# Four-layer graph network with propagation, multi-head attention, polynomial and neighbour convolutions

A Trainium2 kernel in raw Bass, and a series of changes to it. Each change is traced through the code, then its result is given.

The kernel runs four graph layers over 16 graphs of 512 nodes and 64 features, with a row normalisation after each layer. Layers 0, 2 and 3 project feature columns on TensorE and multiply by the adjacency, with operands split into F16 high and low parts and partial results in PSUM banks. Layer 1 is attention: `attention` gives every compute engine the same sequence of slots, and each operation runs a fixed lag behind the slot number, so four engines work on different tiles and heads at once. One SBUF tensor, `arena`, holds most working buffers in two overlapping layouts, and small rings such as TS, PR, PH and CH are reused. Named semaphores that count tiles or units order the engines' work, and each operation waits, directly or through an earlier wait, both for its inputs and for the last reader of the slot that it overwrites.

## The inputs

The reference program's inputs, by name, type and shape:

~~~text
x: float32 [16, 512, 64]
adj: float32 [512, 512]
L0_gnn_net_params: float32 [8192]
L1_gnn_Wh: float32 [8, 64, 128]
L1_gnn_bh: float32 [8, 128]
L1_gnn_W_out: float32 [1024, 64]
L1_gnn_b_out: float32 [64]
L2_gnn_weight: float32 [320, 64]
L2_gnn_bias: float32 [64]
L3_gnn_weight_self: float32 [64, 64]
L3_gnn_weight_neighbor: float32 [64, 64]
L3_gnn_bias: float32 [64]
~~~

## The kernel

This version passes the check below.

~~~python
from contextlib import ExitStack
import concourse.bass as bass
from concourse import mybir
ALU = mybir.AluOpType
ACT = mybir.ActivationFunctionType
F32 = mybir.dt.float32
F16 = mybir.dt.float16
BF16 = mybir.dt.bfloat16
AX = mybir.AxisListType.X
P = 128
B = 16
N = 512
F = 64
NB = N // P
H = 8
D = 128
PAIRS = B // 2
COLS = B * F
EPS = 1e-5
SLOPE = 0.01
NEG = -1e16
S_SCALE = 2.0 ** -6
P_SCALE = 2.0 ** 12
H_SCALE = 2.0 ** -3
Q_SCALE = 2.0 ** -4
ARENA = 38912
SEMAPHORES = """
    ld_adj ld_x ld_w ld_b stored
    zeroed consts bd_sum bd_ready wo wd adjx
    at_ps at_hi at_lo wt_ps wt_sb g_ps g_hi g_lo
    xt_ps xt_sb proj_ps q_hi q_done f_done am_ps am_ev xb q1_hi q1_lo
    r_ready mean_sum mean_neg cen sq var_sum var_eps sd rs x_ready
    xd xvh xvl pt_ps xhh xll
    y_ps y_hi y_lo s_ps s_max s_neg s_exp s_rec s_norm t_ps p_hi p_lo
    av_ps u_sb o_ps bhs c_small c_sb c_hi c_lo h2_ps h2_sb
    hc pm_cols pm_rows xh2 xl2 xv2h xv2l no_ps g2 lr
"""
L_SCORE = 4
L_EXP = 5
L_NORM = 6
L_TR = 8
U_PROJ = 0
U_AV = 13
U_EVAC = 14
U_OUT = 15
U_CAT = 16
U_SPLIT = 17
U_H2 = 19
U_H2E = 20
TAIL = 24
T_RING = 4
P_RING = 8
V_RING = 8
HEAD_SLOTS = NB * H
def build(nc, x, adj, net, wh, bh, w_out, b_out, w2, b2, w_self, w_nb, b3, out):
    with ExitStack() as ctx:
        def sb(name, shape, dt):
            return ctx.enter_context(nc.sbuf_tensor(name, shape, dt))
        X = sb("X", [P, NB, COLS], F32)
        ADJX = sb("ADJX", [P, NB, N], F32)
        MASK = sb("MASK", [P, NB, N], BF16)
        ATh = sb("ATh", [P, NB, N], F16)
        ATl = sb("ATl", [P, NB, N], F16)
        BD = sb("BD", [P, 7, P], F32)
        ident = sb("ident", [P, P], F32)
        identb = sb("identb", [P, P], BF16)
        II = sb("II", [P, P], F32)
        IIs = sb("IIs", [P, F], F32)
        bout = sb("bout", [P, F], F32)
        bias2 = sb("bias2", [P, F], F32)
        bias3 = sb("bias3", [P, F], F32)
        bhT = sb("bhT", [P, H], F32)
        bhS = sb("bhS", [P, H], F32)
        GS = sb("GS", [P, H, P], F16)
        Wd = sb("Wd", [P, H, D], F32)
        WO = sb("WO", [P, H, P], F16)
        stat = sb("stat", [P, 2, 8, B], F32)
        mx = sb("mx", [P, V_RING], F32)
        negm = sb("negm", [P, V_RING], F32)
        rsum = sb("rsum", [P, V_RING], F32)
        rinv = sb("rinv", [P, V_RING], F32)
        arena = sb("arena", [P, ARENA], F32)
        top = [0]
        def part(words, dt=F32):
            a = arena[:, top[0]:top[0] + words]
            top[0] += words
            assert top[0] <= ARENA, top[0]
            return a if dt == F32 else a.bitcast(dt)
        ADJ = part(NB * N).rearrange("p (i m) -> p i m", i=NB)
        WRAW = part(9 * F).rearrange("p (k f) -> p k f", k=9)
        WH2 = part(H * D).rearrange("p (h d) -> p h d", h=H)
        WT = part(H * P).rearrange("p (h d) -> p h d", h=H)
        WOR = part(H * F).rearrange("p (h d) -> p h d", h=H)
        tmpw = part(2 * F).rearrange("p (k f) -> p k f", k=2)
        Qh = part(NB * COLS, F16).rearrange("p (s j c) -> p s j c", s=2, j=NB)
        Ql = part(NB * COLS, F16).rearrange("p (s j c) -> p s j c", s=2, j=NB)
        XT = part(2 * N).rearrange("p (e n) -> p e n", e=2)
        Z = part(NB * COLS).rearrange("p (i c) -> p i c", i=NB)
        F1 = Z
        XB = part(NB * COLS).rearrange("p (i c) -> p i c", i=NB)
        EV = part(2 * COLS).rearrange("p (e c) -> p e c", e=2)
        R = part(2 * COLS).rearrange("p (e c) -> p e c", e=2)
        CEN = part(2 * COLS).rearrange("p (e c) -> p e c", e=2)
        SQ = part(COLS)
        top[0] = 0
        XHH = part(B * N // 2, F16).rearrange("p (b n) -> p b n", b=B)
        G2 = arena[:, 0:NB * COLS].rearrange("p (i c) -> p i c", i=NB)
        XLL = part(B * N // 2, F16).rearrange("p (b n) -> p b n", b=B)
        XV = part(B * N // 2, F16).rearrange("p (b j c) -> p b j c", b=B, j=NB)
        PH = part(N * NB, F16).rearrange("p (e j n) -> p e j n", e=2, j=NB)
        PL = part(N * NB, F16).rearrange("p (e j n) -> p e j n", e=2, j=NB)
        H2S = part(B * N).rearrange("p (b n) -> p b n", b=B)
        PR = part(P_RING * N).rearrange("p (r m) -> p r m", r=P_RING)
        TS = part(T_RING * N).rearrange("p (r m) -> p r m", r=T_RING)
        US = part(2 * N).rearrange("p (e n) -> p e n", e=2)
        CS = part(N)
        C32 = part(N)
        CH = part(N, F16).rearrange("p (e n) -> p e n", e=2)
        CL = part(N, F16).rearrange("p (e n) -> p e n", e=2)
        YS = part(N, F16).rearrange("p (e n) -> p e n", e=2)
        XD = part(2 * N).rearrange("p (e i c) -> p e i c", e=2, i=NB)
        HC = part(2 * N).rearrange("p (e n) -> p e n", e=2)
        XHH2 = part(N, F16).rearrange("p (e n) -> p e n", e=2)
        XLL2 = part(N, F16).rearrange("p (e n) -> p e n", e=2)
        PS = ctx.enter_context(nc.psum_tensor("PS", [P, 8, N], F32))
        bS = [PS[:, 0, :], PS[:, 1, :]]
        bT = [PS[:, 2, :], PS[:, 3, :]]
        bU, bO, bH, bY = PS[:, 4, :], PS[:, 5, :], PS[:, 6, :], PS[:, 7, :]
        S = {name: ctx.enter_context(nc.semaphore(name)) for name in SEMAPHORES.split()}
        def wait(eng, name, value):
            if isinstance(value, int) and value <= 0:
                return
            eng.wait_ge(S[name], value)
            if eng is nc.gpsimd and not isinstance(value, int):
                eng.nop(nofuse=True)
        block = ctx.enter_context(nc.Block())
        class At:
            def __init__(self, phase, it):
                self.heads = phase == "heads"
                self.it = it
                self.base = HEAD_SLOTS * it if self.heads else 2 * NB * it + HEAD_SLOTS * B
                self.ubase = H * it if self.heads else 2 * it + H * B
            def graph(self, u):
                return self.it + u // H if self.heads else 2 * self.it + u
        def slot(s, at, tile_ops, unit_ops, low, high):
            for op, lag in unit_ops:
                if (s - lag) % NB == 0 and low <= s - lag < high:
                    op(at, (s - lag) // NB)
            for op, lag in tile_ops:
                if low <= s - lag < high:
                    op(at, s - lag)
        def attention(eng, tile_ops, head_ops, out_ops):
            far = 1 << 20
            for s in range(HEAD_SLOTS):
                slot(s, At("heads", 0), tile_ops, head_ops, 0, far)
            with eng.Fori(1, B) as it:
                for s in range(HEAD_SLOTS):
                    slot(s, At("heads", it), tile_ops, head_ops, -far, far)
            for s in range(TAIL):
                slot(s, At("heads", B), tile_ops, head_ops, -far, 0)
                slot(s, At("out", 0), tile_ops, out_ops, 0, far)
            with eng.Fori(TAIL // (2 * NB), B // 2) as it:
                for s in range(2 * NB):
                    slot(s, At("out", it), tile_ops, out_ops, -far, far)
            for s in range(TAIL):
                slot(s, At("out", B // 2), tile_ops, out_ops, -far, 0)
        @block.sync
        def _(sp):
            sp.dma_start(ADJ, adj.rearrange("(i p) m -> p i m", p=P)).then_inc(S["ld_adj"], 16)
            for i in range(NB):
                sp.dma_start(X[:, i, :].rearrange("p (b f) -> p b f", b=B),
                             x.rearrange("b (i p) f -> i p b f", p=P)[i]).then_inc(S["ld_x"], 16)
            for half in (0, 1):
                rows = slice(F * half, F * half + F)
                sp.dma_start(WRAW[rows, 0:2, :], net.rearrange("(l f g) -> f l g", f=F, g=F)).then_inc(S["ld_w"], 16)
                sp.dma_start(WRAW[rows, 2:7, :], w2.rearrange("(k f) o -> f k o", f=F)).then_inc(S["ld_w"], 16)
                sp.dma_start(WRAW[rows, 7, :], w_self).then_inc(S["ld_w"], 16)
                sp.dma_start(WRAW[rows, 8, :], w_nb).then_inc(S["ld_w"], 16)
                sp.dma_start(WH2[rows, :, :], wh.rearrange("h c d -> c h d")).then_inc(S["ld_w"], 16)
            sp.dma_start(WOR, w_out.rearrange("(h d) o -> d h o", d=D)).then_inc(S["ld_w"], 16)
            sp.dma_start(bhT[:, :], bh.rearrange("h d -> d h"), allow_slow_non_contiguous=True).then_inc(S["ld_b"], 16)
            for dst, src in ((bout, b_out), (bias2, b2), (bias3, b3)):
                sp.dma_start(dst[:, :], src.rearrange("(a f) -> a f", a=1).broadcast_to([P, F])).then_inc(S["ld_b"], 16)
            for i in range(NB):
                sp.wait_ge(S["x_ready"], 3 * NB + i + 1)
                sp.dma_start(out.rearrange("b (i p) f -> i p b f", p=P)[i],
                             X[:, i, :].rearrange("p (b f) -> p b f", b=B)).then_inc(S["stored"], 16)
            sp.wait_ge(S["stored"], 16 * NB)
        LD_W = 11 * 16
        LD_B = 4 * 16
        PROJ = [[0], [1], [2, 3, 4], [6, 5]]
        FB = [[6, 7], [0, 1]]
        A_OF_P = [0, 1, 2, 4]
        QSET = [0, 1, 0, 1, 0]
        HALF = COLS // 2
        def cols(p):
            return slice(P * p, P * p + P)
        def halfc(c):
            return slice(HALF * c, HALF * c + HALF)
        def blocks(bank):
            return PS[:, bank, :].rearrange("p (i c) -> p i c", i=NB)
        def groups(ap):
            return ap.rearrange("p (b f) -> p b f", b=B)
        @block.gpsimd
        def _(pool):
            pool.memset(ident[:, :], 0.0).then_inc(S["zeroed"], 1)
            pool.memset(II[:, :], 0.0).then_inc(S["zeroed"], 1)
            pool.memset(BD[:, :, :], 0.0).then_inc(S["zeroed"], 1)
            pool.wait_ge(S["zeroed"], 3)
            pool.affine_select(out=ident[:, :], in_=ident[:, :], compare_op=ALU.not_equal, fill=1.0,
                               base=0, pattern=[[-1, P]], channel_multiplier=1).then_inc(S["consts"], 1)
            for k, base in enumerate((0, F, -F)):
                pool.wait_ge(S["consts"], 1 + k)
                pool.affine_select(out=II[:, :], in_=II[:, :], compare_op=ALU.not_equal, fill=1.0,
                                   base=base, pattern=[[-1, P]], channel_multiplier=1).then_inc(S["consts"], 1)
            pool.wait_ge(S["consts"], 4)
            pool.tensor_copy(identb[:, :], ident[:, :]).then_inc(S["consts"], 1)
            pool.tensor_scalar(IIs[:, :], II[:, 0:F], 1.0 / (P_SCALE * H_SCALE), None, ALU.mult).then_inc(S["consts"], 1)
            pool.wait_ge(S["ld_w"], LD_W)
            pool.tensor_scalar(WOR, WOR, H_SCALE, None, ALU.mult).then_inc(S["wo"], 1)
            pool.wait_ge(S["wo"], 1)
            pool.tensor_copy(WO[:, :, 0:F], WOR).then_inc(S["wo"], 1)
            pool.wait_ge(S["wo"], 2)
            pool.tensor_tensor(WO[:, :, F:P], WOR, WO[:, :, 0:F], ALU.subtract).then_inc(S["wo"], 1)
            pool.tensor_scalar(Wd[:, :, :], WH2, 1.0 / P_SCALE, None, ALU.mult).then_inc(S["wd"], 1)
            def centre(ln):
                for i in range(NB):
                    n = NB * ln + i
                    pool.wait_ge(S["mean_sum"], n + 1)
                    pool.tensor_scalar(stat[:, i % 2, 1, :], stat[:, i % 2, 0, :], -1.0 / F, None, ALU.mult)\
                        .then_inc(S["mean_neg"], 1)
                    pool.wait_ge(S["mean_neg"], n + 1)
                    wait(pool, "x_ready", n - 1)
                    pool.tensor_tensor(groups(CEN[:, i % 2, :]), groups(R[:, i % 2, :]),
                                       stat[:, i % 2, 1, :].unsqueeze(2).broadcast_to([P, B, F]), ALU.add)\
                        .then_inc(S["cen"], 1)
            centre(0)
            pool.wait_ge(S["x_ready"], NB)
            def prep(q):
                for e in (0, 1):
                    b = 2 * q + e
                    src = X[:, :, :].rearrange("p i (b f) -> p b i f", b=B)[:, b]
                    wait(pool, "pt_ps", b - 1)
                    for half in (0, 1):
                        pool.tensor_copy(XD[:, e, :, F * half:F * half + F], src).then_inc(S["xd"], 1)
                    wait(pool, "xd", 2 * b + 2)
                    pool.tensor_copy(XV[:, b, :, 0:F], XD[:, e, :, 0:F]).then_inc(S["xvh"], 1)
                    wait(pool, "xvh", b + 1)
                    pool.tensor_tensor(XV[:, b, :, F:P], XD[:, e, :, 0:F], XV[:, b, :, 0:F], ALU.subtract)\
                        .then_inc(S["xvl"], 1)
            prep(0)
            with pool.Fori(1, PAIRS) as q:
                prep(q)
            def negate(at, l):
                k = at.base + l
                wait(pool, "s_exp", k - V_RING + 1)
                wait(pool, "s_max", k + 1)
                r = l % V_RING
                pool.tensor_scalar(negm[:, r:r + 1], mx[:, r:r + 1], -1.0, None, ALU.mult).then_inc(S["s_neg"], 1)
            def norm(at, l):
                wait(pool, "s_rec", at.base + l + 1)
                r = l % V_RING
                pool.tensor_scalar(PR[:, l % P_RING, :], PR[:, l % P_RING, :], rinv[:, r:r + 1], P_SCALE,
                                   ALU.mult, ALU.mult).then_inc(S["s_norm"], 1)
            def split_cat(at, u):
                g = at.ubase + u
                wait(pool, "h2_ps", g - 1)
                wait(pool, "c_sb", g + 1)
                pool.tensor_copy(CH[:, u % 2, :], C32).then_inc(S["c_hi"], 1)
                wait(pool, "c_hi", g + 1)
                pool.tensor_tensor(CL[:, u % 2, :], C32, CH[:, u % 2, :], ALU.subtract).then_inc(S["c_lo"], 1)
            def fetch_h2(at, u):
                b = at.graph(u)
                wait(pool, "h2_sb", b + 1)
                wait(pool, "pm_rows", b - 1)
                pool.tensor_copy(HC[:, u % 2, :], H2S[:, b, :]).then_inc(S["hc"], 1)
            attention(pool, [(negate, L_SCORE), (norm, L_NORM)], [(split_cat, U_SPLIT)],
                      [(fetch_h2, U_PROJ)])
            centre(1)
            for s, bias in ((2, bias2), (3, bias3)):
                pool.wait_ge(S["ld_b"], LD_B)
                pool.wait_ge(S["x_ready"], NB * s)
                for i in range(NB):
                    pool.tensor_tensor(groups(XB[:, i, :]), groups(X[:, i, :]),
                                       bias[:, :].unsqueeze(1).broadcast_to([P, B, F]), ALU.add).then_inc(S["xb"], 1)
                centre(s)
        @block.scalar
        def _(act):
            for j in range(NB):
                act.wait_ge(S["at_ps"], j + 1)
                act.activation(ATh[:, j, :], PS[:, j, :], ACT.Copy).then_inc(S["at_hi"], 1)
            for q in range(2):
                act.wait_ge(S["wt_ps"], q + 1)
                act.activation(WT[:, 4 * q:4 * q + 4, :], blocks(4 + q), ACT.Copy).then_inc(S["wt_sb"], 1)
            for q in range(2):
                act.wait_ge(S["g_ps"], q + 1)
                act.activation(GS[:, 4 * q:4 * q + 4, :], blocks(6 + q), ACT.Copy, scale=S_SCALE).then_inc(S["g_hi"], 1)
            def p_stage(s):
                def take_xt(p):
                    n = PAIRS * s + p
                    act.wait_ge(S["xt_ps"], n + 1)
                    wait(act, "proj_ps", n - 1)
                    act.activation(XT[:, n % 2, :], PS[:, 2 + n % 2, :], ACT.Copy).then_inc(S["xt_sb"], 1)
                take_xt(0)
                for p in range(PAIRS):
                    n = PAIRS * s + p
                    if p + 1 < PAIRS:
                        take_xt(p + 1)
                    act.wait_ge(S["proj_ps"], n + 1)
                    act.activation(Qh[:, QSET[A_OF_P[s]], :, cols(p)], blocks(4 + n % 2), ACT.Copy).then_inc(S["q_hi"], 1)
            def spread(ln, before):
                for i in range(NB + 1):
                    if i < NB:
                        before(i)
                    if i:
                        n = NB * ln + i - 1
                        e = (i - 1) % 2
                        act.wait_ge(S["cen"], n + 1)
                        wait(act, "var_sum", n)
                        act.activation(SQ, CEN[:, e, :], ACT.Square).then_inc(S["sq"], 1)
                        act.wait_ge(S["var_eps"], n + 1)
                        act.activation(stat[:, e, 4, :], stat[:, e, 3, :], ACT.Sqrt).then_inc(S["sd"], 1)
            p_stage(0)
            for i in range(NB):
                for c in (0, 1):
                    act.wait_ge(S["am_ps"], 2 * i + c + 1)
                    act.activation(Z[:, i, halfc(c)], PS[:, c, :], ACT.Relu, scale=1.0 / Q_SCALE).then_inc(S["am_ev"], 1)
            p_stage(1)
            def relu_out(i):
                wait(act, "r_ready", i - 1)
                for c in (0, 1):
                    act.wait_ge(S["am_ps"], 8 + 2 * i + c + 1)
                    act.activation(EV[:, i % 2, halfc(c)], PS[:, c, :], ACT.Relu, scale=1.0 / Q_SCALE).then_inc(S["am_ev"], 1)
            spread(0, relu_out)
            def prep(q):
                for e in (0, 1):
                    wait(act, "pt_ps", 2 * q + e + 1)
                    act.activation(XHH[:, 2 * q + e, :], PS[:, 2 + e, :], ACT.Copy).then_inc(S["xhh"], 1)
            prep(0)
            with act.Fori(1, PAIRS) as q:
                prep(q)
            act.wait_ge(S["ld_b"], LD_B)
            act.activation(bhS[:, :], bhT[:, :], ACT.Copy, scale=SLOPE).then_inc(S["bhs"], 1)
            act.wait_ge(S["bhs"], 1)
            def exps(at, l):
                k = at.base + l
                wait(act, "t_ps", k - P_RING + 1)
                wait(act, "s_rec", k - V_RING + 1)
                wait(act, "s_neg", k + 1)
                r = l % V_RING
                act.activation(PR[:, l % P_RING, :], TS[:, l % T_RING, :], ACT.Exp, bias=negm[:, r:r + 1],
                               accum_out=rsum[:, r:r + 1]).then_inc(S["s_exp"], 1)
            def probs_high(at, l):
                k = at.base + l
                u, i = l // NB, l % NB
                wait(act, "av_ps", at.ubase + u - 1)
                wait(act, "t_ps", k + 1)
                act.activation(PH[:, u % 2, :, P * i:P * i + P], blocks(2 + l % 2), ACT.Copy).then_inc(S["p_hi"], 1)
            def left_high(at, u):
                g = at.ubase + u
                wait(act, "s_ps", at.base + NB * (u - 1))
                wait(act, "y_ps", g + 1)
                act.activation(YS[:, u % 2, :], bY, ACT.Copy).then_inc(S["y_hi"], 1)
            def cat_small(at, u):
                g = at.ubase + u
                h = u % H
                wait(act, "c_sb", g)
                wait(act, "o_ps", g + 1)
                act.activation(CS, bO, ACT.Identity, bias=bhS[:, h:h + 1], scale=SLOPE).then_inc(S["c_small"], 1)
            def keep_h2(at, u):
                if u % H == H - 1:
                    b = at.graph(u)
                    wait(act, "h2_ps", at.ubase + u + 1)
                    act.activation(H2S[:, b, :], bH, ACT.Copy).then_inc(S["h2_sb"], 1)
            def h2_high(at, u):
                b = at.graph(u)
                wait(act, "s_ps", at.base + NB * (u - 1))
                wait(act, "pm_cols", b + 1)
                act.activation(YS[:, u % 2, :], bY, ACT.Copy).then_inc(S["y_hi"], 1)
                act.activation(XHH2[:, u % 2, :], bY, ACT.Copy).then_inc(S["xh2"], 1)
            def h2_rows_high(at, u):
                b = at.graph(u)
                wait(act, "av_ps", H * b + H)
                wait(act, "pm_rows", b + 1)
                act.activation(XV[:, b, :, 0:F], blocks(7)[:, :, 0:F], ACT.Copy).then_inc(S["xv2h"], 1)
            attention(act, [(probs_high, L_TR), (exps, L_EXP)],
                      [(left_high, U_PROJ + 1), (cat_small, U_CAT), (keep_h2, U_H2E)],
                      [(h2_high, U_PROJ + 2), (h2_rows_high, U_PROJ + 4)])
            spread(1, lambda i: None)
            p_stage(2)
            for i in range(NB):
                act.wait_ge(S["am_ev"], 16 + 2 * i + 2)
                act.activation(Qh[:, 1, i, :], F1[:, i, :], ACT.Copy, scale=Q_SCALE).then_inc(S["q1_hi"], 1)
            spread(2, lambda i: None)
            p_stage(3)
            spread(3, lambda i: None)
        @block.vector
        def _(dve):
            dve.wait_ge(S["ld_adj"], 16)
            dve.tensor_scalar(MASK[:, :, :], ADJ, 0.0, NEG * S_SCALE, ALU.is_equal, ALU.mult).then_inc(S["adjx"], 1)
            dve.scalar_tensor_tensor(ADJX[:, :, :], ADJ, 0.0, ADJ, ALU.is_equal, ALU.add).then_inc(S["adjx"], 1)
            dve.wait_ge(S["adjx"], 2)
            dve.tensor_scalar(ADJX[:, :, :], ADJX[:, :, :], 1.0 / S_SCALE, None, ALU.mult).then_inc(S["adjx"], 1)
            dve.wait_ge(S["ld_w"], LD_W)
            dve.wait_ge(S["zeroed"], 3)
            dve.tensor_tensor(tmpw[:, 0, :], WRAW[:, 4, :], WRAW[:, 6, :], ALU.add).then_inc(S["bd_sum"], 1)
            dve.tensor_tensor(tmpw[:, 1, :], WRAW[:, 3, :], WRAW[:, 5, :], ALU.add).then_inc(S["bd_sum"], 1)
            dve.wait_ge(S["bd_sum"], 2)
            for half in (0, 1):
                r = slice(F * half, F * half + F)
                for k, src, scale in ((0, WRAW[r, 0, :], Q_SCALE), (1, WRAW[r, 1, :], Q_SCALE),
                                      (2, tmpw[r, 0, :], 2.0 * Q_SCALE), (3, tmpw[r, 1, :], 1.0),
                                      (5, WRAW[r, 7, :], 1.0), (6, WRAW[r, 8, :], Q_SCALE)):
                    dve.tensor_scalar(BD[r, k, r], src, scale, None, ALU.mult).then_inc(S["bd_ready"], 1)
                dve.tensor_tensor(BD[r, 4, r], WRAW[r, 2, :], tmpw[r, 0, :], ALU.subtract).then_inc(S["bd_ready"], 1)
            for j in range(NB):
                dve.wait_ge(S["at_hi"], j + 1)
                dve.tensor_tensor(ATl[:, j, :], PS[:, j, :], ATh[:, j, :], ALU.subtract).then_inc(S["at_lo"], 1)
            for q in range(2):
                dve.wait_ge(S["g_hi"], q + 1)
                dve.scalar_tensor_tensor(GS[F:P, 4 * q:4 * q + 4, :], blocks(6 + q)[F:P], S_SCALE,
                                         GS[F:P, 4 * q:4 * q + 4, :], ALU.mult, ALU.subtract).then_inc(S["g_lo"], 1)
            def p_stage(s):
                for p in range(PAIRS):
                    n = PAIRS * s + p
                    dve.wait_ge(S["proj_ps"], n + 1)
                    if s == 2:
                        dve.tensor_copy(F1[:, :, cols(p)], blocks(FB[0][n % 2])).then_inc(S["f_done"], 1)
                    if s >= 2:
                        dve.wait_ge(S["xb"], NB * (s - 1))
                        dve.tensor_tensor(XB[:, :, cols(p)], blocks(FB[len(PROJ[s]) - 2][n % 2]),
                                          XB[:, :, cols(p)], ALU.add).then_inc(S["f_done"], 1)
                    dve.wait_ge(S["q_hi"], n + 1)
                    a = QSET[A_OF_P[s]]
                    dve.tensor_tensor(Ql[:, a, :, cols(p)], blocks(4 + n % 2), Qh[:, a, :, cols(p)],
                                      ALU.subtract).then_inc(S["q_done"], 1)
            def norm_rows(ln, before):
                for i in range(NB + 1):
                    if i < NB:
                        n = NB * ln + i
                        e = i % 2
                        wait(dve, "cen", n - 1)
                        before(i)
                        dve.wait_ge(S["r_ready"], n + 1)
                        dve.reduce_sum(stat[:, e, 0, :], groups(R[:, e, :]), AX).then_inc(S["mean_sum"], 1)
                    if i:
                        n = NB * ln + i - 1
                        e = (i - 1) % 2
                        st = lambda k: stat[:, e, k, :]
                        dve.wait_ge(S["sq"], n + 1)
                        dve.reduce_sum(st(2), groups(SQ), AX).then_inc(S["var_sum"], 1)
                        dve.wait_ge(S["var_sum"], n + 1)
                        dve.tensor_scalar(st(3), st(2), 1.0 / F, EPS, ALU.mult, ALU.add).then_inc(S["var_eps"], 1)
                        dve.wait_ge(S["sd"], n + 1)
                        dve.reciprocal(st(5), st(4)).then_inc(S["rs"], 1)
                        dve.wait_ge(S["rs"], 4 * n + 1)
                        dve.tensor_tensor(st(6), st(5), st(5), ALU.mult).then_inc(S["rs"], 1)
                        dve.wait_ge(S["rs"], 4 * n + 2)
                        dve.scalar_tensor_tensor(st(6), st(6), -0.5, st(3), ALU.mult, ALU.mult).then_inc(S["rs"], 1)
                        dve.wait_ge(S["rs"], 4 * n + 3)
                        dve.scalar_tensor_tensor(st(7), st(6), 1.5, st(5), ALU.add, ALU.mult).then_inc(S["rs"], 1)
                        dve.wait_ge(S["rs"], 4 * n + 4)
                        dve.tensor_tensor(groups(X[:, i - 1, :]), groups(CEN[:, e, :]),
                                          st(7).unsqueeze(2).broadcast_to([P, B, F]), ALU.mult).then_inc(S["x_ready"], 1)
            p_stage(0)
            p_stage(1)
            def l0_sum(i):
                dve.wait_ge(S["am_ev"], 8 + 2 * i + 2)
                dve.tensor_tensor(R[:, i % 2, :], EV[:, i % 2, :], X[:, i, :], ALU.add).then_inc(S["r_ready"], 1)
            norm_rows(0, l0_sum)
            def prep(q):
                for e in (0, 1):
                    wait(dve, "xhh", 2 * q + e + 1)
                    dve.tensor_tensor(XLL[:, 2 * q + e, :], PS[:, 2 + e, :], XHH[:, 2 * q + e, :],
                                      ALU.subtract).then_inc(S["xll"], 1)
            prep(0)
            with dve.Fori(1, PAIRS) as q:
                prep(q)
            def scale_max(at, l):
                k = at.base + l
                wait(dve, "s_exp", k - T_RING + 1)
                wait(dve, "s_neg", k - V_RING + 1)
                wait(dve, "s_ps", k + 1)
                dve.nop(nofuse=True)
                r = l % V_RING
                dve.tensor_tensor_reduce(out=TS[:, l % T_RING, :], in0=bS[l % 2], in1=ADJX[:, l % NB, :],
                                         scale=1.0, scalar=-3.0e38, op0=ALU.mult, op1=ALU.max,
                                         accum_out=mx[:, r:r + 1]).then_inc(S["s_max"], 1)
            def recip(at, l):
                k = at.base + l
                wait(dve, "s_norm", k - V_RING + 1)
                wait(dve, "s_exp", k + 1)
                r = l % V_RING
                dve.reciprocal(rinv[:, r:r + 1], rsum[:, r:r + 1]).then_inc(S["s_rec"], 1)
            def probs_low(at, l):
                u, i = l // NB, l % NB
                wait(dve, "p_hi", at.base + l + 1)
                dve.tensor_tensor(PL[:, u % 2, :, P * i:P * i + P], blocks(2 + l % 2),
                                  PH[:, u % 2, :, P * i:P * i + P], ALU.subtract).then_inc(S["p_lo"], 1)
            def left_low(at, u):
                wait(dve, "y_hi", at.ubase + u + 1)
                dve.tensor_tensor(YS[F:P, u % 2, :], bY[F:P], YS[F:P, u % 2, :], ALU.subtract).then_inc(S["y_lo"], 1)
            def take_u(at, u):
                g = at.ubase + u
                if at.heads:
                    wait(dve, "o_ps", g - 1)
                else:
                    wait(dve, "o_ps", H * B)
                    wait(dve, "no_ps", at.graph(u) - 1)
                wait(dve, "av_ps", g + 1)
                dve.tensor_copy(US[:, u % 2, :], bU).then_inc(S["u_sb"], 1)
            def cat(at, u):
                g = at.ubase + u
                h = u % H
                wait(dve, "c_lo", g)
                wait(dve, "c_small", g + 1)
                dve.scalar_tensor_tensor(C32, bO, bhT[:, h:h + 1], CS, ALU.add, ALU.max).then_inc(S["c_sb"], 1)
            def h2_low(at, u):
                b = at.graph(u)
                wait(dve, "xh2", b + 1)
                left_low(at, u)
                dve.tensor_tensor(XLL2[:, u % 2, :], bY, XHH2[:, u % 2, :], ALU.subtract).then_inc(S["xl2"], 1)
            def h2_rows_low(at, u):
                b = at.graph(u)
                wait(dve, "xv2h", b + 1)
                dve.tensor_tensor(XV[:, b, :, F:P], blocks(7)[:, :, F:P], XV[:, b, :, 0:F],
                                  ALU.subtract).then_inc(S["xv2l"], 1)
            def take_out(at, u):
                b = at.graph(u)
                wait(dve, "no_ps", b + 1)
                dve.tensor_tensor(G2.rearrange("p i (b f) -> p b i f", b=B)[:, b],
                                  bO[:, 0:NB * F].rearrange("p (i f) -> p i f", i=NB),
                                  bout[:, :].unsqueeze(1).broadcast_to([P, NB, F]), ALU.add).then_inc(S["g2"], 1)
            attention(dve, [(scale_max, L_SCORE), (recip, L_NORM), (probs_low, L_TR)],
                      [(left_low, U_PROJ + 2), (take_u, U_EVAC), (cat, U_CAT)],
                      [(h2_low, U_PROJ + 2), (h2_rows_low, U_PROJ + 4), (take_u, U_EVAC), (take_out, U_CAT)])
            def l1_sum(i):
                dve.scalar_tensor_tensor(EV[:, i % 2, :], G2[:, i, :], SLOPE, G2[:, i, :], ALU.mult, ALU.max)\
                    .then_inc(S["lr"], 1)
                dve.wait_ge(S["lr"], i + 1)
                dve.tensor_tensor(R[:, i % 2, :], EV[:, i % 2, :], X[:, i, :], ALU.add).then_inc(S["r_ready"], 1)
            dve.wait_ge(S["ld_b"], LD_B)
            dve.wait_ge(S["g2"], B)
            norm_rows(1, l1_sum)
            p_stage(2)
            for i in range(NB):
                for c in (0, 1):
                    dve.wait_ge(S["am_ps"], 16 + 2 * i + c + 1)
                    dve.scalar_tensor_tensor(F1[:, i, halfc(c)], PS[:, c, :], 1.0 / Q_SCALE, F1[:, i, halfc(c)],
                                             ALU.mult, ALU.add).then_inc(S["am_ev"], 1)
                if i:
                    dve.wait_ge(S["q1_hi"], i)
                    dve.scalar_tensor_tensor(Ql[:, 1, i - 1, :], F1[:, i - 1, :], Q_SCALE, Qh[:, 1, i - 1, :],
                                             ALU.mult, ALU.subtract).then_inc(S["q1_lo"], 1)
            dve.wait_ge(S["q1_hi"], NB)
            dve.scalar_tensor_tensor(Ql[:, 1, NB - 1, :], F1[:, NB - 1, :], Q_SCALE, Qh[:, 1, NB - 1, :],
                                     ALU.mult, ALU.subtract).then_inc(S["q1_lo"], 1)
            def sum_of(a):
                def sum_rows(i):
                    for c in (0, 1):
                        dve.wait_ge(S["am_ps"], 8 * a + 2 * i + c + 1)
                        ins = dve.scalar_tensor_tensor(R[:, i % 2, halfc(c)], PS[:, c, :], 1.0 / Q_SCALE,
                                                       XB[:, i, halfc(c)], ALU.mult, ALU.add)
                        ins.then_inc(S["am_ev"], 1)
                    dve.wait_ge(S["am_ev"], 8 * a + 2 * i + 2)
                    dve.engine_nop().then_inc(S["r_ready"], 1)
                return sum_rows
            norm_rows(2, sum_of(3))
            p_stage(3)
            norm_rows(3, sum_of(4))
        @block.tensor
        def _(pe):
            pe.wait_ge(S["ld_adj"], 16)
            pe.wait_ge(S["consts"], 6)
            for j in range(NB):
                for i in range(NB):
                    last = pe.transpose(PS[:, j, P * i:P * i + P], ADJ[:, i, P * j:P * j + P], ident[:, :])
                last.then_inc(S["at_ps"], 1)
            pe.wait_ge(S["ld_w"], LD_W)
            for q in range(2):
                for k in range(4):
                    last = pe.transpose(blocks(4 + q)[:, k, :], WH2[:, 4 * q + k, :], ident[:, :])
                last.then_inc(S["wt_ps"], 1)
            for q in range(2):
                pe.wait_ge(S["wt_sb"], q + 1)
                for k in range(4):
                    last = pe.matmul(blocks(6 + q)[:, k, :], WT[:, 4 * q + k, :], WT[:, 4 * q + k, :],
                                     start=True, stop=True)
                last.then_inc(S["g_ps"], 1)
            pe.wait_ge(S["at_lo"], NB)
            pe.wait_ge(S["wt_sb"], 2)
            pe.wait_ge(S["bd_ready"], 14)
            def p_stage(s):
                src = Z if s == 1 else X
                def turn(p):
                    n = PAIRS * s + p
                    wait(pe, "xt_sb", n - 1)
                    for i in range(NB):
                        last = pe.transpose(blocks(2 + n % 2)[:, i, :], src[:, i, cols(p)], ident[:, :])
                    last.then_inc(S["xt_ps"], 1)
                turn(0)
                for p in range(PAIRS):
                    n = PAIRS * s + p
                    if p + 1 < PAIRS:
                        turn(p + 1)
                    pe.wait_ge(S["xt_sb"], n + 1)
                    wait(pe, "q_done", n - 1)
                    for k, w in enumerate(PROJ[s]):
                        bank = 4 + n % 2 if k == 0 else FB[k - 1][n % 2]
                        for i in range(NB):
                            last = pe.matmul(blocks(bank)[:, i, :], XT[:, n % 2, P * i:P * i + P], BD[:, w, :],
                                             start=True, stop=True)
                    last.then_inc(S["proj_ps"], 1)
            def a_stage(a):
                q = QSET[a]
                def rows(i, m, first):
                    for c in (0, 1):
                        if not first:
                            pe.wait_ge(S["am_ev"], m + c - 1)
                        for k in range(3 * NB):
                            j, way = k % NB, k // NB
                            left = ATl if way == 2 else ATh
                            right = Ql if way == 1 else Qh
                            last = pe.matmul(PS[:, c, :], left[:, j, bass.ds(P * i, P)], right[:, q, j, halfc(c)],
                                             start=(k == 0), stop=(k == 3 * NB - 1))
                        last.then_inc(S["am_ps"], 1)
                rows(0, 8 * a, a == 0)
                with pe.Fori(1, NB) as i:
                    rows(i, 8 * a + 2 * i, False)
            pe.wait_ge(S["ld_x"], 16 * NB)
            p_stage(0)
            pe.wait_ge(S["q_done"], PAIRS)
            a_stage(0)
            pe.wait_ge(S["am_ev"], 8)
            p_stage(1)
            pe.wait_ge(S["q_done"], 2 * PAIRS)
            a_stage(1)
            def prep(q):
                for e in (0, 1):
                    wait(pe, "xd", 4 * q + 2 * e + 2)
                    wait(pe, "xll", 2 * q + e - 1)
                    for i in range(NB):
                        last = pe.transpose(blocks(2 + e)[:, i, :], XD[:, e, i, :], ident[:, :])
                    last.then_inc(S["pt_ps"], 1)
            prep(0)
            with pe.Fori(1, PAIRS) as q:
                prep(q)
            pe.wait_ge(S["g_lo"], 2)
            pe.wait_ge(S["wo"], 3)
            pe.wait_ge(S["wd"], 1)
            pe.wait_ge(S["adjx"], 3)
            pe.wait_ge(S["xll"], B)
            pe.wait_ge(S["xvl"], B)
            def scores(at, l):
                k = at.base + l
                u, i = l // NB, l % NB
                if at.heads:
                    wait(pe, "y_lo", at.ubase + u + 1)
                    hi, lo = XHH[:, at.graph(u), :], XLL[:, at.graph(u), :]
                else:
                    wait(pe, "y_lo", at.ubase + u + 1)
                    wait(pe, "xl2", at.graph(u) + 1)
                    hi, lo = XHH2[:, u % 2, :], XLL2[:, u % 2, :]
                wait(pe, "s_max", k - 1)
                pe.matmul(bS[l % 2], identb[:, :], MASK[:, i, :], start=True, stop=False)
                pe.matmul(bS[l % 2], YS[:, u % 2, P * i:P * i + P], hi, start=False, stop=False)
                pe.matmul(bS[l % 2], YS[:, u % 2, P * i:P * i + P], lo, start=False, stop=True)\
                    .then_inc(S["s_ps"], 1)
            def turn_probs(at, l):
                k = at.base + l
                wait(pe, "p_lo", k - 1)
                wait(pe, "s_norm", k + 1)
                for j in range(NB):
                    last = pe.transpose(blocks(2 + l % 2)[:, j, :], PR[:, l % P_RING, P * j:P * j + P], ident[:, :])
                last.then_inc(S["t_ps"], 1)
            def left_proj(at, u):
                g = at.ubase + u
                wait(pe, "y_lo", g)
                pe.matmul(bY, GS[:, u % H, :], XHH[:, at.graph(u), :], start=True, stop=False)
                pe.matmul(bY, GS[:, u % H, :], XLL[:, at.graph(u), :], start=False, stop=True).then_inc(S["y_ps"], 1)
            def times_values(at, u):
                g = at.ubase + u
                wait(pe, "u_sb", g)
                if not at.heads:
                    wait(pe, "xv2l", at.graph(u) + 1)
                wait(pe, "p_lo", at.base + NB * u + NB)
                for j in range(NB):
                    v = XV[:, at.graph(u), j, :]
                    pe.matmul(bU, v, PH[:, u % 2, j, :], start=(j == 0), stop=False)
                    last = pe.matmul(bU, v, PL[:, u % 2, j, :], start=False, stop=(j == NB - 1))
                last.then_inc(S["av_ps"], 1)
            def head_out(at, u):
                g = at.ubase + u
                wait(pe, "c_sb", g)
                wait(pe, "u_sb", g + 1)
                pe.matmul(bO, Wd[:, u % H, :], US[:, u % 2, :], start=True, stop=True).then_inc(S["o_ps"], 1)
            def add_h2(at, u):
                h = u % H
                if h == 0:
                    wait(pe, "h2_sb", at.graph(u))
                wait(pe, "c_lo", at.ubase + u + 1)
                pe.matmul(bH, WO[:, h, :], CH[:, u % 2, :], start=(h == 0), stop=False)
                pe.matmul(bH, WO[:, h, :], CL[:, u % 2, :], start=False, stop=(h == H - 1)).then_inc(S["h2_ps"], 1)
            def sum_h2(at, u):
                b = at.graph(u)
                wait(pe, "hc", b + 1)
                wait(pe, "y_lo", H * B)
                wait(pe, "xv2l", b)
                pe.matmul(bY, II[:, :], HC[:, u % 2, :], start=True, stop=True).then_inc(S["pm_cols"], 1)
            def sum_h2_rows(at, u):
                b = at.graph(u)
                wait(pe, "xl2", b + 1)
                for i in range(NB):
                    last = pe.matmul(blocks(7)[:, i, :], HC[:, u % 2, P * i:P * i + P], II[:, :],
                                     start=True, stop=True)
                last.then_inc(S["pm_rows"], 1)
            def rows_out(at, u):
                b = at.graph(u)
                wait(pe, "c_sb", H * B)
                wait(pe, "g2", b)
                wait(pe, "u_sb", at.ubase + u + 1)
                for i in range(NB):
                    last = pe.matmul(bO[:, F * i:F * i + F], US[:, u % 2, P * i:P * i + P], IIs[:, :],
                                     start=True, stop=True)
                last.then_inc(S["no_ps"], 1)
            attention(pe, [(scores, L_SCORE), (turn_probs, L_TR)],
                      [(left_proj, U_PROJ), (times_values, U_AV), (head_out, U_OUT), (add_h2, U_H2)],
                      [(sum_h2, U_PROJ + 1), (sum_h2_rows, U_PROJ + 3), (times_values, U_AV), (rows_out, U_OUT)])
            pe.wait_ge(S["x_ready"], 2 * NB)
            p_stage(2)
            pe.wait_ge(S["q_done"], 3 * PAIRS)
            a_stage(2)
            pe.wait_ge(S["q1_lo"], NB)
            a_stage(3)
            pe.wait_ge(S["x_ready"], 3 * NB)
            p_stage(3)
            pe.wait_ge(S["q_done"], 4 * PAIRS)
            a_stage(4)
_INS = ["x", "adj", "L0_gnn_net_params", "L1_gnn_Wh", "L1_gnn_bh", "L1_gnn_W_out", "L1_gnn_b_out",
        "L2_gnn_weight", "L2_gnn_bias", "L3_gnn_weight_self", "L3_gnn_weight_neighbor", "L3_gnn_bias"]
def kernel(**inputs):
    import numpy as _np
    import concourse.bacc as _bacc
    from concourse import mybir as _mybir
    from concourse.bass_utils import run_bass_kernel_spmd as _run
    nc = _bacc.Bacc("TRN2", target_bir_lowering=False, num_devices=1)
    arrays, args = {}, []
    for name in _INS:
        a = _np.ascontiguousarray(inputs[name])
        arrays[f"in_{name}_dram"] = a
        args.append(nc.dram_tensor(f"in_{name}_dram", a.shape, _mybir.dt.from_np(a.dtype), kind="ExternalInput").ap())
    args.append(nc.dram_tensor("out_0_dram", (B, N, F), _mybir.dt.float32, kind="ExternalOutput").ap())
    build(nc, *args)
    r = _run(nc, [arrays], core_ids=[0])
    return r.results[0]["out_0_dram"]
~~~

## The check

Each version is built for the chip and then run in the instruction-level simulator with its race detector on. The run must end, and the outputs must be finite and agree with the reference within bounds. A version can fail by a data race (a PSUM bank conflict among them), a semaphore race, a deadlock, NaN or inf, wrong values, a read of memory that it has not written, or a refusal by the build. The simulator fills memory that was never written with NaN and refuses most reads of bytes that still belong to an earlier tile.

## Change 1, to the kernel above

~~~diff
--- before.py
+++ after.py
@@ -263,18 +263,14 @@
                 pool.tensor_scalar(PR[:, l % P_RING, :], PR[:, l % P_RING, :], rinv[:, r:r + 1], P_SCALE,
                                    ALU.mult, ALU.mult).then_inc(S["s_norm"], 1)
             def split_cat(at, u):
-                g = at.ubase + u
-                wait(pool, "h2_ps", g - 1)
-                wait(pool, "c_sb", g + 1)
-                pool.tensor_copy(CH[:, u % 2, :], C32).then_inc(S["c_hi"], 1)
-                wait(pool, "c_hi", g + 1)
+                wait(pool, "c_hi", at.ubase + u + 1)
                 pool.tensor_tensor(CL[:, u % 2, :], C32, CH[:, u % 2, :], ALU.subtract).then_inc(S["c_lo"], 1)
             def fetch_h2(at, u):
                 b = at.graph(u)
                 wait(pool, "h2_sb", b + 1)
                 wait(pool, "pm_rows", b - 1)
                 pool.tensor_copy(HC[:, u % 2, :], H2S[:, b, :]).then_inc(S["hc"], 1)
-            attention(pool, [(negate, L_SCORE), (norm, L_NORM)], [(split_cat, U_SPLIT)],
+            attention(pool, [(norm, L_NORM), (negate, L_SCORE)], [(split_cat, U_SPLIT)],
                       [(fetch_h2, U_PROJ)])
             centre(1)
             for s, bias in ((2, bias2), (3, bias3)):
@@ -367,6 +363,11 @@
                 wait(act, "c_sb", g)
                 wait(act, "o_ps", g + 1)
                 act.activation(CS, bO, ACT.Identity, bias=bhS[:, h:h + 1], scale=SLOPE).then_inc(S["c_small"], 1)
+            def cat_high(at, u):
+                g = at.ubase + u
+                wait(act, "h2_ps", g - 1)
+                wait(act, "c_sb", g + 1)
+                act.activation(CH[:, u % 2, :], C32, ACT.Copy).then_inc(S["c_hi"], 1)
             def keep_h2(at, u):
                 if u % H == H - 1:
                     b = at.graph(u)
@@ -384,7 +385,7 @@
                 wait(act, "pm_rows", b + 1)
                 act.activation(XV[:, b, :, 0:F], blocks(7)[:, :, 0:F], ACT.Copy).then_inc(S["xv2h"], 1)
             attention(act, [(probs_high, L_TR), (exps, L_EXP)],
-                      [(left_high, U_PROJ + 1), (cat_small, U_CAT), (keep_h2, U_H2E)],
+                      [(left_high, U_PROJ + 1), (cat_small, U_CAT), (cat_high, U_SPLIT), (keep_h2, U_H2E)],
                       [(h2_high, U_PROJ + 2), (h2_rows_high, U_PROJ + 4)])
             spread(1, lambda i: None)
             p_stage(2)
~~~

The rounding of C32 into CH moves from a tensor_copy in GpSimd's split_cat to a new ScalarE function cat_high, split_cat keeps only a c_hi wait and the subtract, and GpSimd runs norm before negate. Two things are to be checked: whether c_hi and c_lo order every reuse of C32, CH and CL, and whether norm ahead of negate leaves the engines' waits free of a cycle.

`cat` writes C32 behind `wait(dve, "c_lo", g)`. Unit g-1's `c_lo` comes from the subtract, which reads C32 and starts only at `c_hi` g, after `cat_high` of g-1 has read it. `cat_high` of unit g fills `CH[:, u % 2, :]` behind `wait(act, "h2_ps", g - 1)`. By then `add_h2` of g-2 has completed, and it had waited for that unit's `c_lo`, so both readers have left the slot. The subtract into CL needs `c_hi` g+1, raised behind the same `h2_ps` wait, so the old CL has been read.

`norm` of tile l and `negate` of tile l+2 share GpSimd's slot l+6. `norm` needs `recip` of l, which VectorE runs behind `scale_max` of l+2. `recip` needs `exps` of l, hence `negate` of l from slot l+4. `scale_max` needs `s_neg` l-5 and `s_exp` l-1. `negate` of l+2 is in neither chain. `cat_high` of unit u, in slot 4u+17, needs `cat` from slot 4u+16 and `add_h2` of u-2 from slot 4u+11, so no wait closes a circle.

Verdict: it passes the check.

Result: the version passed the check.

## Change 2, to the kernel above

~~~diff
--- before.py
+++ after.py
@@ -122,6 +122,7 @@
         HC = part(2 * N).rearrange("p (e n) -> p e n", e=2)
         XHH2 = part(N, F16).rearrange("p (e n) -> p e n", e=2)
         XLL2 = part(N, F16).rearrange("p (e n) -> p e n", e=2)
+        XV2 = part(N, F16).rearrange("p (e j c) -> p e j c", e=2, j=NB)
         PS = ctx.enter_context(nc.psum_tensor("PS", [P, 8, N], F32))
         bS = [PS[:, 0, :], PS[:, 1, :]]
         bT = [PS[:, 2, :], PS[:, 3, :]]
@@ -685,7 +686,7 @@
                     wait(pe, "xv2l", at.graph(u) + 1)
                 wait(pe, "p_lo", at.base + NB * u + NB)
                 for j in range(NB):
-                    v = XV[:, at.graph(u), j, :]
+                    v = XV[:, at.graph(u), j, :] if at.heads else XV2[:, u % 2, j, :]
                     pe.matmul(bU, v, PH[:, u % 2, j, :], start=(j == 0), stop=False)
                     last = pe.matmul(bU, v, PL[:, u % 2, j, :], start=False, stop=(j == NB - 1))
                 last.then_inc(S["av_ps"], 1)
~~~

The change adds a two-slot F16 buffer XV2 at the end of the second arena layout, and times_values takes its values operand from it in the out phase. Two things are to be checked: whether each XV2 slot holds its graph's values when times_values reads it, and whether the xv2l wait covers the writes to the buffer that the matmuls read.

In the out phase `h2_rows_high` writes `XV[:, b, :, 0:F]` and `h2_rows_low` writes `XV[:, b, :, F:P]`, so a graph's values go to XV, which is words 8192 to 12287 of the arena. XV2 comes after XLL2. The second layout's parts up to there add up to 37376 words, so XV2 is words 37376 to 37887, inside the 38912 of `ARENA`. The first layout, from ADJ to SQ, ends at word 29888. XV2's words therefore lie above every buffer that the engines fill, in both layouts.

`xv2l` rises on the subtract into `XV[:, b, :, F:P]`. `wait(pe, "xv2l", at.graph(u) + 1)` thus proves that XV of graph b is complete and says nothing about XV2.

At the first out unit, 13 slots into the out phase, that wait passes and the matmul loads `XV2[:, u % 2, j, :]` with u = 0 and j = 0. It reads memory that was never written. On a chip, whatever those words hold would be multiplied into `bU`.

Verdict: it reads memory that it has not written, or goes out of bounds.

Result: the version read memory that it had not written, or went out of bounds.

~~~text
RuntimeError: Attempt to read data for sbuf tensor arena (id: 29) accessed memory that's uninitialized
~~~

## Change 3, to the kernel above

~~~diff
--- before.py
+++ after.py
@@ -36,17 +36,17 @@
     hc pm_cols pm_rows xh2 xl2 xv2h xv2l no_ps g2 lr
 """
 L_SCORE = 4
-L_EXP = 5
-L_NORM = 6
-L_TR = 8
+L_EXP = 6
+L_NORM = 7
+L_TR = 9
 U_PROJ = 0
-U_AV = 13
-U_EVAC = 14
-U_OUT = 15
-U_CAT = 16
-U_SPLIT = 17
-U_H2 = 19
-U_H2E = 20
+U_AV = 15
+U_EVAC = 16
+U_OUT = 18
+U_CAT = 19
+U_SPLIT = 20
+U_H2 = 22
+U_H2E = 23
 TAIL = 24
 T_RING = 4
 P_RING = 8
~~~

The change raises the slot lags from L_EXP through U_H2E by one to three slots and leaves L_SCORE, U_PROJ, TAIL and the ring sizes as they were. Two things are to be checked: whether every wait is met by work that its engine reaches without a cycle, TS, PR and PH reuse included, and whether TAIL covers the largest lag so that both phases drain fully.

`scale_max` of tile l, in slot l+4, reuses a TS slot at `s_exp` l-3, which `exps` of l-4 supplies in slot l+2. `exps` of l, in slot l+6, reuses PR at `t_ps` l-7, from `turn_probs` of l-8 in slot l+1. `probs_high` for unit u starts in slot 4u+9 and needs `times_values` of u-2 from slot 4u+7. The unit chain runs `probs_low` 4u+12, `times_values` 4u+15, `take_u` 4u+16, `head_out` 4u+18, `cat` 4u+19, `split_cat` 4u+20, `add_h2` 4u+22, `keep_h2` 4u+23. `cat` also needs `split_cat` of u-1, from slot 4u+16. Each wait points to an earlier slot, or inside a slot from PE to ScalarE to VectorE to GpSimd, so no circle forms.

The largest lag is 23 and `TAIL` is 24. The last head unit's `keep_h2` falls in tail slot 19. The out loop starts at 24 // 8 = 3, so tile 24 - lag follows 23 - lag, and the closing tail runs the last `take_out` in slot 15. The first out `take_u`, in slot 16, wants `o_ps` 128, complete with slot 14.

Verdict: it passes the check.

Result: the version passed the check.

## Change 4, on top of change 3

~~~diff
--- before.py
+++ after.py
@@ -263,18 +263,14 @@
                 pool.tensor_scalar(PR[:, l % P_RING, :], PR[:, l % P_RING, :], rinv[:, r:r + 1], P_SCALE,
                                    ALU.mult, ALU.mult).then_inc(S["s_norm"], 1)
             def split_cat(at, u):
-                g = at.ubase + u
-                wait(pool, "h2_ps", g - 1)
-                wait(pool, "c_sb", g + 1)
-                pool.tensor_copy(CH[:, u % 2, :], C32).then_inc(S["c_hi"], 1)
-                wait(pool, "c_hi", g + 1)
+                wait(pool, "c_hi", at.ubase + u + 1)
                 pool.tensor_tensor(CL[:, u % 2, :], C32, CH[:, u % 2, :], ALU.subtract).then_inc(S["c_lo"], 1)
             def fetch_h2(at, u):
                 b = at.graph(u)
                 wait(pool, "h2_sb", b + 1)
                 wait(pool, "pm_rows", b - 1)
                 pool.tensor_copy(HC[:, u % 2, :], H2S[:, b, :]).then_inc(S["hc"], 1)
-            attention(pool, [(negate, L_SCORE), (norm, L_NORM)], [(split_cat, U_SPLIT)],
+            attention(pool, [(norm, L_NORM), (negate, L_SCORE)], [(split_cat, U_SPLIT)],
                       [(fetch_h2, U_PROJ)])
             centre(1)
             for s, bias in ((2, bias2), (3, bias3)):
@@ -367,6 +363,11 @@
                 wait(act, "c_sb", g)
                 wait(act, "o_ps", g + 1)
                 act.activation(CS, bO, ACT.Identity, bias=bhS[:, h:h + 1], scale=SLOPE).then_inc(S["c_small"], 1)
+            def cat_high(at, u):
+                g = at.ubase + u
+                wait(act, "h2_ps", g - 1)
+                wait(act, "c_sb", g + 1)
+                act.activation(CH[:, u % 2, :], C32, ACT.Copy).then_inc(S["c_hi"], 1)
             def keep_h2(at, u):
                 if u % H == H - 1:
                     b = at.graph(u)
@@ -384,7 +385,7 @@
                 wait(act, "pm_rows", b + 1)
                 act.activation(XV[:, b, :, 0:F], blocks(7)[:, :, 0:F], ACT.Copy).then_inc(S["xv2h"], 1)
             attention(act, [(probs_high, L_TR), (exps, L_EXP)],
-                      [(left_high, U_PROJ + 1), (cat_small, U_CAT), (keep_h2, U_H2E)],
+                      [(left_high, U_PROJ + 1), (cat_small, U_CAT), (cat_high, U_SPLIT), (keep_h2, U_H2E)],
                       [(h2_high, U_PROJ + 2), (h2_rows_high, U_PROJ + 4)])
             spread(1, lambda i: None)
             p_stage(2)
~~~

With the longer lags in place, the copy of C32 into CH moves from split_cat on GpSimd to cat_high on ScalarE at U_SPLIT, and GpSimd runs norm before negate. Two things are to be checked: whether the c_hi wait alone orders split_cat after the reads of the old CL, and whether cat_high's c_sb and h2_ps waits are met without ScalarE blocking work they depend on.

CL has two slots, and `add_h2` is their reader. `cat_high` raises `c_hi` once per unit, so `c_hi` g+1 means that unit g's copy is complete. That copy started behind `wait(act, "h2_ps", g - 1)`, so `add_h2` of g-2 had finished with `CL[:, u % 2, :]`. It also started behind `c_sb` g+1, so C32 holds unit g. The one wait carries all three facts to the subtract.

ScalarE reaches `cat_high` of unit u in slot 4u+20. `c_sb` comes from `cat` in slot 4u+19, which needs `cat_small` from ScalarE's slot 4u+19 and `split_cat` of u-1 from slot 4u+16. VectorE work ahead of it, such as `recip` of 4u+11, needs `exps` from ScalarE's slot 4u+17. `h2_ps` comes from `add_h2` of u-2 in slot 4u+14, fed by `split_cat` in slot 4u+12. All that ScalarE owes stands earlier in its own queue. On GpSimd, `norm` of 4u+13 leads back to `negate` of 4u+13 in slot 4u+17, while the `negate` behind it handles 4u+16. Every wait is met.

Verdict: it passes the check.

Result: the version passed the check.

## Change 5, on top of change 4

~~~diff
--- before.py
+++ after.py
@@ -263,7 +263,11 @@
                 pool.tensor_scalar(PR[:, l % P_RING, :], PR[:, l % P_RING, :], rinv[:, r:r + 1], P_SCALE,
                                    ALU.mult, ALU.mult).then_inc(S["s_norm"], 1)
             def split_cat(at, u):
-                wait(pool, "c_hi", at.ubase + u + 1)
+                g = at.ubase + u
+                wait(pool, "h2_ps", g - 1)
+                wait(pool, "c_sb", g + 1)
+                pool.tensor_copy(CH[:, u % 2, :], C32).then_inc(S["c_hi"], 1)
+                wait(pool, "c_hi", g + 1)
                 pool.tensor_tensor(CL[:, u % 2, :], C32, CH[:, u % 2, :], ALU.subtract).then_inc(S["c_lo"], 1)
             def fetch_h2(at, u):
                 b = at.graph(u)
~~~

The change gives split_cat on GpSimd its h2_ps and c_sb waits and its tensor_copy of C32 into CH, with an increment of c_hi, while cat_high stays in ScalarE's list. Two things are to be checked: whether all writes to a CH slot are ordered against each other and against its readers, and whether c_hi at g + 1 means that unit g's CH is complete.

`cat_high` on ScalarE and `split_cat` on GpSimd both write `CH[:, u % 2, :]` for the same unit. Each waits for `h2_ps` g-1 and `c_sb` g+1. For unit 0 the first value is -1, so `wait` returns, and `c_sb` 1 is the only condition. `c_sb` comes from `cat`, which had waited for `c_small`, so GpSimd's copy is ordered behind ScalarE's `cat_small` of unit 0. `cat_high` of unit 0 stands behind `cat_small` in ScalarE's stream, one slot later, beyond that order. Engines synchronise only through semaphores, says the Trainium skill's page "Trainium Architecture — The Big Picture". Two engines write CH slot 0 in slot 20 with nothing between them: a data race.

The second place fails too. `c_hi` now rises by 2 per unit, while the subtract waits for g+1. Unit 1 wants 2, and unit 0's pair already gives 2, so the wait can pass with neither copy of unit 1 complete. That needs unit 1; the unordered writes meet at unit 0, ahead of GpSimd's first `c_hi` wait.

Verdict: it fails with a data race.

Result: the version failed with a data race.

~~~text
RaceCondition: Single-core race (core 0)
WRITE(arena) without proper synchronization with prior op WRITE(arena) which is Activation instruction #113, but this WRITE is only synchronized with Activation instructions through #110.
Prior Instruction I-1456 : ACT Activation wait:S[c_sb]>=1 out=[dt.float16@arena_set+65536:[[77824, 128], [1, 512]]] in=[dt.float32@arena_set+32256:[[38912, 128], [1, 512]], 0, 1, 0] func=ActivationFunctionType.Copy  update:S[c_hi]++1
Current Instruction I-293 :  PL TensorCopy wait:S[c_sb]>=1 out=[dt.float16@arena_set+65536:[[77824, 128], [1, 512]]] in=[dt.float32@arena_set+32256:[[38912, 128], [1, 512]]]  update:S[c_hi]++1
~~~
